# A change to a kernel

A Trainium2 kernel in raw Bass. Each change is traced through the code before it is run; then its result is given, and at the end why.

## The inputs

From the reference program:

~~~python
kernel_name = 'mk_prb_d1_jaxref_r4_b363d1'
_drawn_inputs = setup_inputs
def setup_inputs(seed: int=0):
    np.random.seed(seed)
    _w = jnp.asarray
    def _L0_attn_setup():
        import jax, jax.numpy as jnp
        import numpy as np
        BSZ, L, D, N = (2, 512, 256, 16)
        key = jax.random.key(seed)
        ks = jax.random.split(key, 6)
        x = jax.random.normal(ks[0], (BSZ, L, D), dtype=jnp.float32)
        A = -0.5 - 0.5 * jax.random.uniform(ks[1], (D, N), dtype=jnp.float32)
        s = 1.0 / np.sqrt(D)
        W_delta = jax.random.normal(ks[2], (D, D), dtype=jnp.float32) * s
        delta_bias = jnp.zeros((D,), dtype=jnp.float32)
        W_B = jax.random.normal(ks[3], (D * N, D), dtype=jnp.float32) * s
        W_C = jax.random.normal(ks[4], (D * N, D), dtype=jnp.float32) * s
        return {'x': x, 'A': A, 'W_delta': W_delta, 'delta_bias': delta_bias, 'W_B': W_B, 'W_C': W_C}
    _L0_attn_in = _L0_attn_setup()
    def _L0_ffn_setup():
        import jax, jax.numpy as jnp
        import numpy as np
        E = 8
        K = 2
        D = 256
        P = 1024
        key = jax.random.key(seed)
        ks = jax.random.split(key, 8)
        s = lambda fan_in: 1.0 / np.sqrt(fan_in)
        x = jax.random.normal(ks[0], (2, 512, D), dtype=jnp.float32)
        W1 = jax.random.normal(ks[1], (E, D, P), dtype=jnp.float32) * s(D)
        b1 = jax.random.normal(ks[2], (E, P), dtype=jnp.float32) * 0.01
        W2 = jax.random.normal(ks[3], (E, P, D), dtype=jnp.float32) * s(P)
        b2 = jax.random.normal(ks[4], (E, D), dtype=jnp.float32) * 0.01
        Wr = jax.random.normal(ks[5], (D, E), dtype=jnp.float32) * s(D)
        br = jax.random.normal(ks[6], (E,), dtype=jnp.float32) * 0.01
        return {'x': x, 'W1': W1, 'b1': b1, 'W2': W2, 'b2': b2, 'Wr': Wr, 'br': br}
    _L0_ffn_in = _L0_ffn_setup()
    _d = {'L0_attn_x': _L0_attn_in['x'], 'L0_attn_A': _L0_attn_in['A'], 'L0_attn_W_delta': _L0_attn_in['W_delta'], 'L0_attn_delta_bias': _L0_attn_in['delta_bias'], 'L0_attn_W_B': _L0_attn_in['W_B'], 'L0_attn_W_C': _L0_attn_in['W_C'], 'L0_ffn_W1': _L0_ffn_in['W1'], 'L0_ffn_b1': _L0_ffn_in['b1'], 'L0_ffn_W2': _L0_ffn_in['W2'], 'L0_ffn_b2': _L0_ffn_in['b2'], 'L0_ffn_Wr': _L0_ffn_in['Wr'], 'L0_ffn_br': _L0_ffn_in['br']}
    _x0 = _d['L0_attn_x']
    _d['L0_attn_x'] = jax.random.normal(jax.random.fold_in(jax.random.key(seed), 1), (2, 2048, 256), dtype=_x0.dtype)
    del _x0
    return _d
def setup_inputs(seed=0):
    import zlib
    import numpy as np
    out = dict(_drawn_inputs(seed))
    spreads = {'L0_attn_delta_bias': (0.0, 0.1)}
    factors = {'L0_ffn_b1': 38.052, 'L0_ffn_b2': 25.632, 'L0_ffn_br': 5.714}
    for name, (base, spread) in spreads.items():
        noise = np.random.default_rng([zlib.crc32(name.encode()), seed]).standard_normal(out[name].shape)
        drawn = base * np.exp(spread * noise) if base else spread * noise
        out[name] = jnp.asarray(drawn.astype(out[name].dtype))
    for name, factor in factors.items():
        out[name] = (out[name] * factor).astype(out[name].dtype)
    return out
~~~

## The kernel

This version passes the check below. Parts that the changes do not touch are left out, as marked.

~~~python
from contextlib import ExitStack
import concourse.bass as bass
import concourse.mybir as mybir
from concourse.alu_op_type import AluOpType as ALU
F32 = mybir.dt.float32
F16 = mybir.dt.float16
I32 = mybir.dt.int32
U32 = mybir.dt.uint32
ACT = mybir.ActivationFunctionType
AX = mybir.AxisListType
P = 128
B, L, D = 2, 2048, 256
T = B * L
N = 16
E = 8
F = 1024
KC = D // P
FC = F // P
NT = T // P
CH = 512
CT = CH // P
NCH = T // CH
RCH = L // CH
EPS = 1e-5
WSCALE = 64.0
BT = 256
BS = BT // P
NBLK = 2 * T // BT + E - 1
NSLOT = NBLK * BT
MAXB = T // BT
BIG = 3.0e38
TILES = KC * N
PIECE = 1024
NPIECE = 4
class Chain:
    def __init__(self, eng, sem):
        self.eng, self.sem, self.n = eng, sem, 0
# ... lines 38 to 51 left out
def softplus_parts(nc, act, keep, src, z_ready, z_count, chain, chain_at, taken, ln_done):
# ... lines 53 to 59 left out
    act.wait_ge(chain, chain_at + KC)
    nc.scalar.activation(keep["zt"][:], keep["zt"][:], ACT.Exp, scale=-1.0).then_inc(chain, 1)
    act.wait_ge(chain, chain_at + (KC + 1))
    nc.scalar.activation(keep["zt"][:], keep["zt"][:], ACT.Ln, bias=1.0).then_inc(ln_done, 1)
def prologue(nc, io, keep, banks, ctx):
    def sb(name, shape, dt):
        return ctx.enter_context(nc.sbuf_tensor(name, shape, dt))
    def sem(name):
        return ctx.enter_context(nc.semaphore(name))
    GN = 2
    GW = GN * D
    NG = N // GN
    stB, stC = (keep["yall"][:, m:m + 2].rearrange("p a b c -> p (a b c)").rearrange(
        "p (r c m) -> p r c m", r=2, c=KC) for m in (0, 2))
    xall = keep["xall"]
    xcur = sb("xcur", [P, 2, CT, D], F32)
# ... lines 76 to 86 left out
    ones = sb("ones", [P, P], F16)
    tri = sb("tri", [P, P], F16)
    rev = sb("rev", [P, E], F32)
    thr = sb("thr", [P, MAXB], F32)
    blk = sb("blk", [P, NBLK], F32)
    one_r = sb("one_r", [P, NT * E], F32)
    zero = keep["yall"][:, NCH - 1, 0, 0:D]
    rel, zt, dcur = keep["rel"], keep["zt"], keep["dcur"]
    small_in = sem("small_in")
    wgrp_in = [sem("wgrp_in0"), sem("wgrp_in1")]
    x_in = [sem("x_in0"), sem("x_in1")]
    consts = sem("consts")
    zero_set = sem("zero_set")
    b_hi = sem("b_hi")
    b_lo = sem("b_lo")
    c_hi = sem("c_hi")
    c_lo = sem("c_lo")
    wd_hi = sem("wd_hi")
    wd_lo = sem("wd_lo")
    stat_chain = sem("stat_chain")
    act_chain = sem("act_chain")
    var_ready = sem("var_ready")
    std_ready = sem("std_ready")
    xn_ready = sem("xn_ready")
    xn_kept = sem("xn_kept")
    xt_ready = sem("xt_ready")
    xt_hi = sem("xt_hi")
    xt_lo = sem("xt_lo")
    gap_ready = sem("gap_ready")
    gap_exp = sem("gap_exp")
    cnt_ready = sem("cnt_ready")
    cnt_sum = sem("cnt_sum")
    sc_ready = sem("sc_ready")
    z_ready = sem("z_ready")
    z_chain = sem("z_chain")
    ln_ready = sem("ln_ready")
    delta_ready = sem("delta_ready")
    wb_v = io["WBT"].rearrange("(c p) m -> p c m", p=P)
    wc_v = io["WCT"].rearrange("(c p) m -> p c m", p=P)
    x_v = io["x"].rearrange("b (i p) d -> p b i d", p=P)
    WB = keep["WB"][:].rearrange("p h c n d -> p h c (n d)")
    WC = keep["WC"][:].rearrange("p h c n d -> p h c (n d)")
    xT = keep["xT"]
    def router_sb(name):
        return sb(name, [P, NT, E], F32)
    sc, oh1, oh2, tmp = router_sb("sc"), router_sb("oh1"), router_sb("oh2"), router_sb("tmp")
    mx = sb("mx", [P, 2, NT], F32)
    top = sb("top", [P, NT], F32)
    M = sb("M", [P, E, NT], F32)
    cs = sb("cs", [P, E, NT], F32)
    rowc = sb("rowc", [P, E], F16)
    before = sb("before", [P, E], F32)
# ... lines 139 to 144 left out
    ebf = sb("ebf", [P, NBLK], F32)
    def xt_at(part, kc, i, par, lo=0, n=CH):
        return xT[:, bass.ds(i * 2 + par, 1), part, kc, lo:lo + n].squeeze(1)
    block = ctx.enter_context(nc.Block())
    @block.sync
    def _(sp):
        for b in range(B):
            sp.dma_start(xall[:, b * NT // B:(b + 1) * NT // B, :], x_v[:, b, :, :]).then_inc(x_in[b], 16)
        sp.dma_start(stWd[:], io["WdT"].rearrange("(c p) m -> p c m", p=P)).then_inc(small_in, 16)
        sp.dma_start(stWr[:], io["Wr"].rearrange("(c p) m -> p c m", p=P)).then_inc(small_in, 16)
        sp.dma_start(brb[:], io["br"].partition_broadcast(P)).then_inc(small_in, 16)
        sp.dma_start(keep["A"][:], io["A"].rearrange("(h p) n -> p h n", p=P)).then_inc(small_in, 16)
        sp.dma_start(keep["dbias"][:], io["dbias"]).then_inc(small_in, 16)
        with sp.Fori(0, NG // 2) as i:
            for par in range(2):
                sp.wait_ge(b_lo, i * 2 + (par + 1))
                sp.wait_ge(c_lo, i * 2 + (par + 1))
                at = i * (2 * GW) + par * GW
                sp.dma_start(stB[:, par], wb_v[:, :, bass.ds(at, GW)]).then_inc(wgrp_in[par], 16)
                sp.dma_start(stC[:, par], wc_v[:, :, bass.ds(at, GW)]).then_inc(wgrp_in[par], 16)
        sp.wait_ge(zero_set, 1)
        sp.dma_start(io["xs"].rearrange("(p r) d -> p r d", p=P),
                     zero.unsqueeze(1).broadcast_to([P, NSLOT // P, D])).then_inc(keep["zeros_out"], 16)
    @block.gpsimd
    def _(pool):
        pool.sem_inc(c_lo, 2)
        pool.sem_inc(xn_kept, 2)
        nc.gpsimd.memset(zero, 0.0).then_inc(zero_set, 1)
        nc.gpsimd.memset(ident[:], 0.0)
        nc.gpsimd.memset(tri[:], 1.0)
        nc.gpsimd.memset(ones[:], 1.0)
        nc.gpsimd.memset(one_r[:], 1.0).then_inc(consts, 1)
        pool.wait_ge(consts, 1)
        nc.gpsimd.affine_select(out=ident[:], in_=ident[:], compare_op=ALU.not_equal, fill=1.0, base=0,
                                pattern=[[-1, P]], channel_multiplier=1)
        nc.gpsimd.affine_select(out=tri[:], in_=tri[:], compare_op=ALU.is_gt, fill=0.0, base=0,
                                pattern=[[1, P]], channel_multiplier=-1)
        nc.gpsimd.iota(rev[:], pattern=[[-1, E]], base=E, channel_multiplier=0,
                       allow_small_or_imprecise_dtypes=True)
        nc.gpsimd.iota(thr[:], pattern=[[BT, MAXB]], base=0, channel_multiplier=0,
                       allow_small_or_imprecise_dtypes=True)
        nc.gpsimd.iota(blk[:], pattern=[[1, NBLK]], base=0, channel_multiplier=0,
                       allow_small_or_imprecise_dtypes=True).then_inc(consts, 1)
        with pool.Fori(0, NG // 2) as i:
            for par in range(2):
                pool.wait_ge(xn_ready, i * 2 + (par + 1))
                nc.gpsimd.tensor_copy(xall[:, bass.ds(i * (2 * CT) + par * CT, CT), :], xcur[:, par]).then_inc(xn_kept, 1)
                pool.wait_ge(c_hi, i * 2 + (par + 1))
                at = i * (2 * GW) + par * GW
                nc.gpsimd.tensor_tensor(WC[:, 1, :, bass.ds(at, GW)], stC[:, par], WC[:, 0, :, bass.ds(at, GW)],
                                        ALU.subtract).then_inc(c_lo, 1)
        pool.wait_ge(ln_ready, 1)
        nc.gpsimd.tensor_tensor(dcur[:, 0], rel[:, 0], zt[:, 0], ALU.add).then_inc(delta_ready, 1)
        pool.wait_ge(delta_ready, 1)
    @block.scalar
    def _(act):
        act.wait_ge(small_in, 80)
        nc.scalar.activation(stWd[:], stWd[:], ACT.Copy, scale=WSCALE).then_inc(act_chain, 1)
        nc.scalar.activation(stWr[:], stWr[:], ACT.Copy, scale=WSCALE).then_inc(act_chain, 1)
        act.wait_ge(act_chain, 2)
        nc.scalar.activation(Wd[:, 0], stWd[:], ACT.Copy).then_inc(wd_hi, 1)
        nc.scalar.activation(Wr[:, 0], stWr[:], ACT.Copy).then_inc(wd_hi, 1)
        act.wait_ge(var_ready, 1)
        nc.scalar.activation(va[:], vb[:], ACT.Sqrt).then_inc(std_ready, 1)
        def weight_group(i, par):
            at = i * (2 * GW) + par * GW
            act.wait_ge(wgrp_in[par], i * 32 + 32)
            nc.scalar.activation(stC[:, par], stC[:, par], ACT.Copy, scale=WSCALE).then_inc(act_chain, 1)
            nc.scalar.activation(WB[:, 0, :, bass.ds(at, GW)], stB[:, par], ACT.Copy, scale=WSCALE).then_inc(b_hi, 1)
            act.wait_ge(act_chain, i * 2 + (par + 3))
            nc.scalar.activation(WC[:, 0, :, bass.ds(at, GW)], stC[:, par], ACT.Copy).then_inc(c_hi, 1)
        with act.Fori(0, NCH // 2) as i:
            for par in range(2):
                weight_group(i, par)
                for kc in range(KC):
                    act.wait_ge(xt_ready, i * (2 * KC) + ((par + 2) * KC + kc + 1))
                    nc.scalar.activation(xt_at(0, kc, i, par), banks[par * KC + kc][:], ACT.Copy).then_inc(xt_hi, 1)
        softplus_parts(nc, act, keep, banks[4:6], z_ready, 1, z_chain, 0, None, ln_ready)
        act.wait_ge(gap_ready, 1)
        nc.scalar.activation(keep["w"][:, 1, :], keep["w"][:, 0, :], ACT.Exp).then_inc(gap_exp, 1)
    @block.vector
    def _(dve):
        v = nc.vector
        dve.sem_inc(b_lo, 2)
        dve.sem_inc(xt_lo, 2 * KC)
        for b in range(B):
            dve.wait_ge(x_in[b], 16)
            with dve.Fori(b * (NT // B // 4), (b + 1) * (NT // B // 4)) as i:
                for q in range(4):
                    one = bass.ds(i * 4 + q, 1)
                    v.bn_stats(stats[:, one, :].rearrange("p a b -> p (a b)"),
                               xall[:, one, :].rearrange("p a b -> p (a b)")).then_inc(stat_chain, 1)
        ch = Chain(dve, stat_chain)
        ch.n = NT
# ... lines 239 to 258 left out
        with dve.Fori(0, NCH // 2) as i:
            for par in range(2):
                dve.wait_ge(xn_kept, i * 2 + (par + 1))
                dve.wait_ge(xt_ready, i * (2 * KC) + KC * (par + 1))
                for q in range(CT):
                    t = i * (2 * CT) + (par * CT + q)
                    ins = v.tensor_scalar(xcur[:, par, q, :], xall[:, bass.ds(t, 1), :].rearrange("p a b -> p (a b)"),
                                          mean[:, bass.ds(t, 1)], rstd[:, bass.ds(t, 1)],
                                          ALU.subtract, ALU.mult)
                ins.then_inc(xn_ready, 1)
            for par in range(2):
                at = i * (2 * GW) + par * GW
                dve.wait_ge(b_hi, i * 2 + (par + 1))
                v.scalar_tensor_tensor(WB[:, 1, :, bass.ds(at, GW)], stB[:, par], WSCALE, WB[:, 0, :, bass.ds(at, GW)],
                                       ALU.mult, ALU.subtract).then_inc(b_lo, 1)
                for kc in range(KC):
                    dve.wait_ge(xt_hi, i * (2 * KC) + (par * KC + kc + 1))
# ... lines 276 to 298 left out
        last = cs[:, :, NT - 1]
# ... lines 300 to 321 left out
        ch.run(v.tensor_scalar(keep["eblk"][:], ebf[:], float(E - 1), None, ALU.min))
# ... lines 323 to 327 left out
    def _(pe):
        mm = nc.tensor.matmul
        pe.sem_inc(xt_ready, 2 * KC)
        pe.wait_ge(consts, 2)
        pe.wait_ge(wd_lo, 2)
        with pe.Fori(0, NCH // 2) as i:
            for par in range(2):
                pe.wait_ge(xn_ready, i * 2 + par + 1)
                pe.wait_ge(xt_lo, i * (2 * KC) + KC * (par + 1))
                for kc in range(KC):
                    for q in range(CT):
                        ins = nc.tensor.transpose(banks[par * KC + kc][:, q * P:(q + 1) * P],
                                                  xcur[:, par, q, kc * P:(kc + 1) * P], ident[:])
                    ins.then_inc(xt_ready, 1)
            for par in range(2):
                at = i * (2 * CH) + par * CH
                pe.wait_ge(xt_lo, i * (2 * KC) + (par + 3) * KC)
                for q in range(CT):
                    n = 0
                    for kc in range(KC):
                        for a, b in ((0, 0), (0, 1), (1, 0), (1, 1)):
                            n += 1
                            ins = mm(banks[6][:, bass.ds(i * (2 * CT * E) + (par * CT + q) * E, E)],
                                     xt_at(a, kc, i, par, q * P, P), Wr[:, b, kc, :],
                                     start=(n == 1), stop=(n == 4 * KC))
                ins.then_inc(sc_ready, 1)
        project_z(nc, keep, banks[4:6], 0, z_ready)
        pe.wait_ge(cnt_ready, 1)
        mm(banks[7][:, 0:E], tri[:], rowc[:], start=True, stop=True)
        mm(banks[7][:, E:2 * E], ones[:], rowc[:], start=True, stop=True).then_inc(cnt_sum, 1)
def scan_phase(nc, io, keep, banks, ctx, row):
    split_weights, combine = row == 0, row == 1
    def sb(name, shape, dt):
        return ctx.enter_context(nc.sbuf_tensor(f"{name}_{row}", shape, dt))
    def sem(name):
        return ctx.enter_context(nc.semaphore(f"{name}_{row}"))
    AR = 4
# ... lines 365 to 372 left out
    xT, WB, WC, A = keep["xT"], keep["WB"], keep["WC"], keep["A"]
# ... lines 374 to 389 left out
    U_CR, UX_CR, H_CR, HC_CR, ACC_CR, ST_CR, D_CR = 2, 1, AR, 2, 1, AR, 1
    ACCS = TILES - KC
    Z_AT, Z_LOG, D_NEXT, D_HERE = 3, 6, 20, 2
# ... lines 393 to 401 left out
    if combine:
# ... lines 403 to 405 left out
        xres = sb("xres", [P, 2, CT, D], F32)
        ob = sb("ob", [P, 2, CT, D], F32)
        sidx = sb("sidx", [P, 2, 2, CT], U32)
        ycur_done = sem("ycur_done")
        idx_done = sem("idx_done")
        turned = sem("turned")
        gathered = [sem("gathered0"), sem("gathered1")]
        xres_in = [sem("xres_in0"), sem("xres_in1")]
        o_ready = sem("o_ready")
        o_step = sem("o_step")
        o_used = sem("o_used")
        out_sent = [sem("out_sent0"), sem("out_sent1")]
    STEPS = 2 * CT
    def tile(s):
        return s // N, s % N
    def chunk(t, c):
        return t[:, bass.ds(c + row * RCH, 1)].squeeze(1)
    def group_chunk(c, g, last):
        return NCH - 1 if last and g == 0 else c + 3 * g
    def group_at(c, g, last):
        return c * 2 + (1 - g if last else g)
    def group_tiles(c, g, last):
        return bass.ds(group_chunk(c, g, last) * CT, CT)
    def chunks(eng, body):
        if combine:
            with eng.Fori(0, RCH - 1) as c:
                body(c, False)
            body(RCH - 1, True)
        else:
            with eng.Fori(0, RCH) as c:
                body(c, False)
    PIECES = E * NPIECE // RCH
    EPC = E // RCH
    STRIDE = TILES // PIECES
    def store_piece(sp, c, k):
        ex = c * EPC + k // NPIECE
        sp.wait_ge(p_lo, c * PIECES + (k + 1 + 2))
        sp.dma_start(io["wsplit"][bass.ds(ex, 1), :, k % NPIECE, :, :].rearrange("a p h f -> p (a h) f"),
                     whl[:, k % 2]).then_inc(piece_out[k % 2], 16)
    block = ctx.enter_context(nc.Block())
    @block.sync
    def _(sp):
        if split_weights:
            with sp.Fori(0, RCH) as c:
                for k in range(PIECES):
                    par = k % 2
                    ex = c * EPC + k // NPIECE
                    pc = k % NPIECE
                    sp.wait_ge(p_lo, c * PIECES + (k + 1))
                    if pc < KC:
                        src = io["W1"][bass.ds(ex, 1), pc * P:(pc + 1) * P, :].rearrange("a p f -> p (a f)")
                        sp.dma_start(wst[:, par, :], src).then_inc(piece_in[par], 16)
                    else:
                        fc = (pc - KC) * (FC // 2)
                        src = io["W2"][bass.ds(ex, 1), fc * P:(fc + FC // 2) * P, :]\
                            .rearrange("a (c p) d -> p (a c) d", p=P)
                        sp.dma_start(wst[:, par, :].rearrange("p (c d) -> p c d", d=D), src).then_inc(piece_in[par], 16)
                    if k >= 1:
                        store_piece(sp, c, k - 1)
                store_piece(sp, c, PIECES - 1)
            for par in range(2):
                sp.wait_ge(piece_out[par], (RCH * PIECES // 2 + 1) * 16)
        def body(c, last):
            order = (1, 0) if last else (0, 1)
            for g in order:
                sp.wait_ge(o_used, c * 2 + (g + 1))
                sp.dma_start(xres[:, g], io["x_tok"][:, group_tiles(c, g, last), :]).then_inc(xres_in[g], 16)
            for g in order:
                sp.wait_ge(o_ready, group_at(c, g, last) + 1)
                sp.dma_start(io["out_tok"][:, group_tiles(c, g, last), :], ob[:, g]).then_inc(out_sent[g], 16)
        if combine:
            chunks(sp, body)
            for g in range(2):
                sp.wait_ge(out_sent[g], (RCH + 1) * 16)
    @block.scalar
    def _(act):
        act.sem_inc(state_saved, ST_CR)
        if split_weights:
            act.wait_ge(keep["zeros_out"], 16)
        act.sem_inc(z_taken, KC)
        def save_state(c, s):
            act.wait_ge(h_done, c * TILES + (s + 1 + H_CR))
            nc.scalar.activation(state[:, s:s + 1], hb[:, s % AR, CH - 1:CH], ACT.Copy).then_inc(state_saved, 1)
        def body(c, last):
            for s in range(TILES):
                hf, n = tile(s)
                if n == 0:
                    act.wait_ge(delta_done, c * 2 + (hf + 1))
                act.wait_ge(h_done, c * TILES + (s + 1))
                nc.scalar.activation(aexp[:, s % AR], dcur[:, hf, :], ACT.Exp,
                                     scale=A[:, hf, n:n + 1]).then_inc(a_ready, 1)
                if s >= 3:
                    save_state(c, s - 3)
                if s == Z_LOG and not last:
                    act.wait_ge(delta_done, c * 2 + 2)
                    softplus_parts(nc, act, keep, Ops, z_ready, c + 1, z_chain, c * (KC + 1), z_taken, ln_done)
                if split_weights and s % STRIDE == 1:
                    k = s // STRIDE
                    par = k % 2
                    act.wait_ge(piece_in[par], (c * (PIECES // 2) + (k // 2 + 1)) * 16)
                    nc.scalar.activation(wst[:, par, :], wst[:, par, :], ACT.Copy, scale=WSCALE).then_inc(p_scaled, 1)
                    act.wait_ge(piece_out[par], (c * (PIECES // 2) + (k // 2 + 1)) * 16)
                    act.wait_ge(p_scaled, c * PIECES + (k + 1))
                    nc.scalar.activation(whl[:, par, 0, :], wst[:, par, :], ACT.Copy).then_inc(p_hi, 1)
                if combine and s in (5, 19) and not (last and s == 5):
                    take_y(c, s // 19, last)
            for s in range(TILES - 3, TILES):
                save_state(c, s)
            if last:
                take_y(c, 0, last)
        def take_y(c, g, last):
            act.wait_ge(acc_done, (c + (1 if last and g == 0 else 0)) * ACCS + 1)
            act.wait_ge(turned, group_at(c, g, last) + 1)
            nc.scalar.activation(ycur[:, g], yall[:, bass.ds(group_chunk(c, g, last), 1)].squeeze(1), ACT.Copy,
                                 scale=1.0 / (WSCALE * WSCALE)).then_inc(ycur_done, 1)
        chunks(act, body)
    @block.gpsimd
    def _(pool):
        pool.sem_inc(ux_done, UX_CR)
        pool.sem_inc(delta_done, D_CR)
        if split_weights:
            pool.sem_inc(p_lo, 2)
            pool.sem_inc(piece_out[0], 16)
            pool.sem_inc(piece_out[1], 16)
            pool.wait_ge(keep["zeros_out"], 16)
        if combine:
            pool.sem_inc(out_sent[0], 16)
            pool.sem_inc(out_sent[1], 16)
        def body(c, last, scatter=()):
            pool.wait_ge(ux_done, c * TILES + 1)
            nc.gpsimd.tensor_tensor(x32[:], chunk(xT, c)[:, 0], chunk(xT, c)[:, 1], ALU.add).then_inc(x32_done, 1)
            pool.wait_ge(x32_done, c + 1)
            if combine:
                pool.wait_ge(o_used, c * 2 + 2)
                for g in range(2):
                    ins = nc.gpsimd.tensor_copy(sidx[:, g], keep["slot"][:, :, group_tiles(c, g, last)])
                ins.then_inc(idx_done, 1)
                pool.wait_ge(idx_done, c + 1)
            for s in range(TILES):
                hf, n = tile(s)
                pool.wait_ge(u_done, c * TILES + (s + 1 + U_CR))
                pool.wait_ge(h_done, c * TILES + (s + AR - 1))
                nc.gpsimd.tensor_tensor(uxb[:, s % 2], ub[:, s % 2], x32[:, hf], ALU.mult).then_inc(ux_done, 1)
                if s == D_HERE:
                    pool.wait_ge(a_ready, c * TILES + 1)
                    nc.gpsimd.tensor_tensor(dcur[:, 1], rel[:, 1], zt[:, 1], ALU.add).then_inc(delta_done, 1)
                if s == D_NEXT and not last:
                    pool.wait_ge(a_ready, c * TILES + N)
                    pool.wait_ge(ln_done, c + 1)
                    nc.gpsimd.tensor_tensor(dcur[:, 0], rel[:, 0], zt[:, 0], ALU.add).then_inc(delta_done, 1)
                if split_weights and s % STRIDE == 3:
                    k = s // STRIDE
                    par = k % 2
                    pool.wait_ge(p_hi, c * PIECES + (k + 1))
                    nc.gpsimd.tensor_tensor(whl[:, par, 1, :], wst[:, par, :], whl[:, par, 0, :],
                                            ALU.subtract).then_inc(p_lo, 1)
                for i, k in scatter[s:s + 1]:
                    nc.gpsimd.indirect_dma_start(
                        out=io["xs"], out_offset=bass.IndirectOffsetOnAxis(keep["slot"][:, k, i:i + 1], 0),
                        in_=keep["xall"][:, i, :], in_offset=None).then_inc(keep["scattered"], 16)
                if combine and s < 4 * CT:
                    g, q, k = s // (2 * CT), s % (2 * CT) // 2, s % 2
                    nc.gpsimd.indirect_dma_start(
                        out=gat[:, g, q, k, :], out_offset=None, in_=io["ys"],
                        in_offset=bass.IndirectOffsetOnAxis(sidx[:, g, k, q:q + 1], 0)).then_inc(gathered[g], 16)
        if split_weights:
            todo = [(i, k) for i in range(NT) for k in range(2)]
            straight = len(todo) // TILES
            for c in range(straight):
                body(c, False, todo[c * TILES:(c + 1) * TILES])
            with pool.Fori(straight, RCH) as c:
                body(c, False)
            pool.wait_ge(keep["scattered"], len(todo) * 16)
        else:
            chunks(pool, body)
    @block.vector
    def _(dve):
        v = nc.vector
        dve.sem_inc(u_done, U_CR)
        dve.sem_inc(h_done, H_CR)
        dve.sem_inc(hc_done, HC_CR)
        dve.sem_inc(acc_done, ACC_CR)
        if combine:
            dve.sem_inc(o_used, 2)
            dve.sem_inc(o_step, STEPS)
        v.memset(state[:], 0.0)
        def u_op(c, s):
            dve.wait_ge(a_ready, c * TILES + (s + 1))
            dve.wait_ge(B_ready, c * TILES + (s + 1))
            v.scalar_tensor_tensor(ub[:, s % 2], aexp[:, s % AR], -1.0, Bps[s % 2][:], ALU.add,
                                   ALU.mult).then_inc(u_done, 1)
        def scan_op(c, s):
            dve.wait_ge(ux_done, c * TILES + (s + 1 + UX_CR))
            dve.wait_ge(state_saved, c * TILES + (s + 1))
            v.tensor_tensor_scan(hb[:, s % AR], aexp[:, s % AR], uxb[:, s % 2], state[:, s:s + 1],
                                 ALU.mult, ALU.add).then_inc(h_done, 1)
        def hc_op(c, s):
            hf, n = tile(s)
            dve.wait_ge(C_ready, c * TILES + (s + 1))
            dve.wait_ge(h_done, c * TILES + (s + 1 + H_CR))
            dst = Yps[hf][:] if n == 0 else hcb[:, s % 2]
            v.scalar_tensor_tensor(dst, hb[:, s % AR], keep["rA"][:, hf, n:n + 1], Cps[s % 2][:], ALU.mult,
                                   ALU.mult).then_inc(hc_done, 1)
        def acc_op(c, s):
            hf, n = tile(s)
            if n == 0:
                return
            dve.wait_ge(hc_done, c * TILES + (s + 1 + HC_CR))
            dve.wait_ge(acc_done, c * ACCS + (hf * (N - 1) + n - 1 + ACC_CR))
            dst = chunk(yall, c)[:, hf] if n == N - 1 else Yps[hf][:]
            v.tensor_tensor(dst, Yps[hf][:], hcb[:, s % 2], ALU.add).then_inc(acc_done, 1)
        def out_op(c, g, k, last):
            q = k % CT
            at = group_at(c, g, last)
            tok = bass.ds(group_chunk(c, g, last) * CT + q, 1)
            if k < CT:
                if k == 0:
                    dve.wait_ge(gathered[g], c * (2 * CT * 16) + 2 * CT * 16)
                    dve.wait_ge(out_sent[g], c * 16 + 16)
                    dve.wait_ge(turned, at + 3)
                v.scalar_tensor_tensor(ob[:, g, q], gat[:, g, q, 0], keep["w"][:, 0, tok],
                                       Ops[q // 2][:, q % 2 * D:(q % 2 + 1) * D], ALU.mult, ALU.add).then_inc(o_step, 1)
            elif k < STEPS:
                dve.wait_ge(o_step, at * STEPS + (q + 1 + STEPS))
                v.scalar_tensor_tensor(ob[:, g, q], gat[:, g, q, 1], keep["w"][:, 1, tok], ob[:, g, q],
                                       ALU.mult, ALU.add).then_inc(o_step, 1)
            else:
                dve.wait_ge(xres_in[g], c * 16 + 16)
                dve.wait_ge(o_step, at * STEPS + 2 * STEPS)
                v.tensor_tensor(ob[:, g], ob[:, g], xres[:, g], ALU.add).then_inc(o_ready, 1)
                dve.wait_ge(o_ready, at + 1)
                dve.sem_inc(o_used, 1)
        def body(c, last):
            for s in range(TILES):
                u_op(c, s)
                if s >= 1:
                    scan_op(c, s - 1)
                if s >= 2:
                    acc_op(c, s - 2)
                if s >= 1:
                    hc_op(c, s - 1)
                if combine and not last and 10 <= s <= 10 + STEPS:
                    out_op(c, 0, s - 10, last)
                if combine and s >= 23:
                    out_op(c, 1, s - 23, last)
            scan_op(c, TILES - 1)
            acc_op(c, TILES - 2)
            hc_op(c, TILES - 1)
            acc_op(c, TILES - 1)
            if last:
                for k in range(STEPS + 1):
                    out_op(c, 0, k, last)
        chunks(dve, body)
    @block.tensor
    def _(pe):
        mm = nc.tensor.matmul
        if combine:
            pe.sem_inc(turned, 2)
        def project(bank, W, c, s, done):
            hf, n = tile(s)
            k = 0
            for kc in range(KC):
                for a, b in ((0, 0), (0, 1), (1, 0)):
                    k += 1
                    ins = mm(bank[:], W[:, a, kc, n, hf * P:(hf + 1) * P], chunk(xT, c)[:, b, kc, :],
                             start=(k == 1), stop=(k == 3 * KC))
            ins.then_inc(done, 1)
        def project_c(c, s):
            pe.wait_ge(hc_done, c * TILES + (s + 1))
            project(Cps[s % 2], WC, c, s, C_ready)
        def turn(c, g, last):
            pe.wait_ge(ycur_done, group_at(c, g, last) + 1)
            pe.wait_ge(o_step, group_at(c, g, last) * STEPS + CT)
            pe.wait_ge(z_taken, (c + (0 if last else 1)) * KC + KC)
            for q in range(CT):
                for hf in range(KC):
# ... lines 682 to 685 left out
        def body(c, last):
            for s in range(TILES):
                pe.wait_ge(u_done, c * TILES + (s + 1))
                project(Bps[s % 2], WB, c, s, B_ready)
                if s >= 1:
                    project_c(c, s - 1)
                if s == Z_AT and not last:
                    if combine:
                        pe.wait_ge(o_step, c * (2 * STEPS) + CT)
                    pe.wait_ge(z_taken, c * KC + KC)
                    project_z(nc, keep, Ops, c + (row * RCH + 1), z_ready)
                if combine and s == 8 and not last:
                    turn(c, 0, last)
                if combine and s == 21:
                    turn(c, 1, last)
            project_c(c, TILES - 1)
            if last:
                turn(c, 0, last)
        chunks(pe, body)
def expert_phase(nc, io, keep, banks, ctx):
    def sb(name, shape, dt):
        return ctx.enter_context(nc.sbuf_tensor(name, shape, dt))
    def sem(name):
        return ctx.enter_context(nc.semaphore(name))
# ... lines 710 to 720 left out
    w1_in = [sem("w1_in0"), sem("w1_in1")]
# ... lines 722 to 733 left out
    PAIRS = FC // 2
    xs_v = io["xs"].rearrange("(b s p) d -> p b s d", s=BS, p=P)
    ys_v = io["ys"].rearrange("(b s p) d -> p b s d", s=BS, p=P)
    block = ctx.enter_context(nc.Block())
    @block.sync
    def _(sp):
        def load(b, par):
            ex = sp.value_load(keep["eblk"][0:1, bass.ds(b, 1)], min_val=0, max_val=E - 1)
            sp.wait_ge(T_done, b + 1)
            sp.dma_start(xb[:, par], xs_v[:, bass.ds(b, 1)].rearrange("p b s d -> p (b s) d")).then_inc(xb_in[par], 16)
            sp.wait_ge(H_done, b * PAIRS + PAIRS)
            sp.wait_ge(gelu_done, b * FC + FC)
            sp.dma_start(w1[:, par], io["wsplit"][bass.ds(ex, 1), :, 0:KC].rearrange("a p c h f -> p (a c) h f"))\
                .then_inc(w1_in[par], 16)
            sp.dma_start(b1[:, par], io["b1"][bass.ds(ex, 1)].rearrange("a p c -> p (a c)")).then_inc(w1_in[par], 16)
        def store(b, par):
            sp.wait_ge(y_taken, b + (1 + 2))
            sp.dma_start(ys_v[:, bass.ds(b, 1)].rearrange("p b s d -> p (b s) d"), yo[:, par]).then_inc(y_out[par], 16)
        sp.sem_inc(y_out[0], 16)
        sp.sem_inc(y_out[1], 16)
        sp.wait_ge(keep["scattered"], 2 * NT * 16)
        load(0, 0)
        load(1, 1)
        with sp.Fori(0, NBLK // 2 - 1) as i:
            for par in range(2):
                load(i * 2 + (2 + par), par)
                store(i * 2 + par, par)
        load(NBLK - 1, 0)
        store(NBLK - 3, 0)
        store(NBLK - 2, 1)
        store(NBLK - 1, 0)
        sp.wait_ge(y_out[0], (NBLK // 2 + 2) * 16)
        sp.wait_ge(y_out[1], (NBLK // 2 + 1) * 16)
    @block.gpsimd
    def _(pool):
        def load(b, par):
            ex = pool.value_load(keep["eblk"][0:1, bass.ds(b, 1)], min_val=0, max_val=E - 1)
            pool.wait_ge(y_taken, b + 1)
            pool.dma_start(w2[:, par].rearrange("p c h f d -> p c h (f d)"),
                           io["wsplit"][bass.ds(ex, 1), :, KC:NPIECE].rearrange("a p c h f -> p (a c) h f"))\
                .then_inc(w2_in[par], 16)
            pool.dma_start(b2[:, par], io["b2"][bass.ds(ex, 1), :].broadcast_to([P, D])).then_inc(w2_in[par], 16)
        with pool.Fori(0, NBLK // 2) as i:
            for par in range(2):
                load(i * 2 + par, par)
        load(NBLK - 1, 0)
    @block.tensor
    def _(pe):
        mm = nc.tensor.matmul
# ... lines 783 to 793 left out
        def hidden(b, par, half):
            pe.wait_ge(xlo_done, b + 1 + 2)
            pe.wait_ge(w1_in[par], half * 32 + 32)
            for fc in range(FC):
                if fc % 2 == 0:
# ... lines 799 to 837 left out
    def _(act):
        act.sem_inc(gelu_done, 2 * FC)
        def x_high(b, par):
            act.wait_ge(T_done, b + 1 + 2)
            act.wait_ge(H_done, b * PAIRS + PAIRS)
            nc.scalar.activation(xbt[:, par, 0].rearrange("p c s -> p (c s)"), Tps[par][:], ACT.Copy).then_inc(xhi_done, 1)
        def gelus(b, par, half):
            act.wait_ge(w1_in[par], half * 32 + 32)
            for fc in range(FC):
                if fc % 2 == 0:
                    act.wait_ge(H_done, b * PAIRS + (fc // 2 + 1 + 2 * PAIRS))
                if fc % (FC // 2) == 0:
                    act.wait_ge(hlo_done, b * 2 + (fc // (FC // 2) + 1 + 2))
                nc.scalar.activation(h32[:, fc, :], Hps[fc // 2][:, fc % 2 * BT:(fc % 2 + 1) * BT],
                                     ACT.Gelu_apprx_tanh, bias=b1[:, par, fc:fc + 1],
                                     scale=1.0 / WSCALE).then_inc(gelu_done, 1)
        x_high(0, 0)
        with act.Fori(0, NBLK // 2) as i:
            gelus(i * 2, 0, i)
            x_high(i * 2 + 1, 1)
            gelus(i * 2 + 1, 1, i)
            x_high(i * 2 + 2, 0)
        gelus(NBLK - 1, 0, NBLK // 2)
    @block.vector
    def _(dve):
        v = nc.vector
        dve.sem_inc(xlo_done, 2)
        dve.sem_inc(hlo_done, 4)
        dve.sem_inc(y_taken, 2)
        def x_low(b, par):
            dve.wait_ge(xhi_done, b + 1)
            v.tensor_tensor(xbt[:, par, 1].rearrange("p c s -> p (c s)"), Tps[par][:],
                            xbt[:, par, 0].rearrange("p c s -> p (c s)"), ALU.subtract).then_inc(xlo_done, 1)
        def split_h(b, par):
            dve.wait_ge(Y_done, b + 1)
            for q in range(2):
                fs = slice(q * (FC // 2), (q + 1) * (FC // 2))
                dve.wait_ge(gelu_done, b * FC + ((q + 1) * (FC // 2) + 2 * FC))
                v.tensor_copy(hs[:, par, 0, fs, :], h32[:, fs, :]).then_inc(hhi_done, 1)
                dve.wait_ge(hhi_done, b * 2 + (q + 1))
                v.tensor_tensor(hs[:, par, 1, fs, :], h32[:, fs, :], hs[:, par, 0, fs, :],
                                ALU.subtract).then_inc(hlo_done, 1)
        def take_y(b, par, half):
            dve.wait_ge(Y_done, b + 1 + 2)
            dve.wait_ge(y_out[par], half * 16 + 16)
            v.scalar_tensor_tensor(yo[:, par], Yps[par][:].rearrange("p (s d) -> p s d", d=D), 1.0 / WSCALE,
                                   b2[:, par].unsqueeze(1).broadcast_to([P, BS, D]), ALU.mult,
                                   ALU.add).then_inc(y_taken, 1)
        x_low(0, 0)
        split_h(0, 0)
        x_low(1, 1)
        with dve.Fori(0, NBLK // 2 - 1) as i:
            split_h(i * 2 + 1, 1)
            x_low(i * 2 + 2, 0)
            take_y(i * 2, 0, i)
            split_h(i * 2 + 2, 0)
            x_low(i * 2 + 3, 1)
            take_y(i * 2 + 1, 1, i)
        split_h(NBLK - 2, 1)
        x_low(NBLK - 1, 0)
        take_y(NBLK - 3, 0, NBLK // 2 - 1)
        split_h(NBLK - 1, 0)
        take_y(NBLK - 2, 1, NBLK // 2 - 1)
        take_y(NBLK - 1, 0, NBLK // 2)
def program(nc, io):
    io["xs"] = nc.dram_tensor("xs", [NSLOT, D], F32).ap()
    io["ys"] = nc.dram_tensor("ys", [NSLOT, D], F32).ap()
    io["wsplit"] = nc.dram_tensor("wsplit", [E, P, NPIECE, 2, PIECE], F16).ap()
    io["x_tok"] = io["x"].rearrange("b (i p) d -> p (b i) d", p=P)
    io["out_tok"] = io["out"].rearrange("b (i p) d -> p (b i) d", p=P)
    with ExitStack() as ctx:
        keep = {}
        def kp(name, shape, dt):
            keep[name] = ctx.enter_context(nc.sbuf_tensor(f"k_{name}", shape, dt))
# ... lines 912 to 926 left out
        keep["scattered"] = ctx.enter_context(nc.semaphore("scattered"))
        keep["zeros_out"] = ctx.enter_context(nc.semaphore("zeros_out"))
        banks = [ctx.enter_context(nc.psum_tensor(f"bank{i}", [P, 512], F32)) for i in range(8)]
        with ExitStack() as rows:
            keep["xall"] = rows.enter_context(nc.sbuf_tensor("xall", [P, NT, D], F32))
# ... lines 932 to 939 left out
def kernel(**inputs):
# ... lines 941 to 960 left out
    io = {k: nc.dram_tensor(f"in_{k}", v.shape, mybir.dt.from_np(v.dtype), kind="ExternalInput").ap()
          for k, v in arrays.items()}
    io["out"] = nc.dram_tensor("out", (B, L, D), F32, kind="ExternalOutput").ap()
# ... lines 964 to 967 left out
~~~

## The check

Each version is built for the chip and then run in the instruction-level simulator with its race detector on. The run must end, and the outputs must be finite and agree with the reference within bounds. A version can fail by a data race, a semaphore race, a deadlock, NaN or inf, wrong values, a read of memory that it has not written, or a refusal by the build. The simulator fills memory that was never written with NaN and refuses most reads of bytes that still belong to an earlier tile.

## Change 1, to the kernel above

~~~diff
--- before.py
+++ after.py
@@ -90,11 +90,13 @@
     thr = sb("thr", [P, MAXB], F32)
     blk = sb("blk", [P, NBLK], F32)
     one_r = sb("one_r", [P, NT * E], F32)
+    wscale = sb("wscale", [P, 1], F32)
     zero = keep["yall"][:, NCH - 1, 0, 0:D]
     rel, zt, dcur = keep["rel"], keep["zt"], keep["dcur"]
     small_in = sem("small_in")
     wgrp_in = [sem("wgrp_in0"), sem("wgrp_in1")]
-    x_in = [sem("x_in0"), sem("x_in1")]
+    XP = 4
+    x_in = [sem(f"x_in{k}") for k in range(XP)]
     consts = sem("consts")
     zero_set = sem("zero_set")
     b_hi = sem("b_hi")
@@ -109,6 +111,7 @@
     std_ready = sem("std_ready")
     xn_ready = sem("xn_ready")
     xn_kept = sem("xn_kept")
+    c_scaled = sem("c_scaled")
     xt_ready = sem("xt_ready")
     xt_hi = sem("xt_hi")
     xt_lo = sem("xt_lo")
@@ -123,7 +126,6 @@
     delta_ready = sem("delta_ready")
     wb_v = io["WBT"].rearrange("(c p) m -> p c m", p=P)
     wc_v = io["WCT"].rearrange("(c p) m -> p c m", p=P)
-    x_v = io["x"].rearrange("b (i p) d -> p b i d", p=P)
     WB = keep["WB"][:].rearrange("p h c n d -> p h c (n d)")
     WC = keep["WC"][:].rearrange("p h c n d -> p h c (n d)")
     xT = keep["xT"]
@@ -148,8 +150,9 @@
     block = ctx.enter_context(nc.Block())
     @block.sync
     def _(sp):
-        for b in range(B):
-            sp.dma_start(xall[:, b * NT // B:(b + 1) * NT // B, :], x_v[:, b, :, :]).then_inc(x_in[b], 16)
+        for k in range(XP):
+            tiles = slice(k * NT // XP, (k + 1) * NT // XP)
+            sp.dma_start(xall[:, tiles, :], io["x_tok"][:, tiles, :]).then_inc(x_in[k], 16)
         sp.dma_start(stWd[:], io["WdT"].rearrange("(c p) m -> p c m", p=P)).then_inc(small_in, 16)
         sp.dma_start(stWr[:], io["Wr"].rearrange("(c p) m -> p c m", p=P)).then_inc(small_in, 16)
         sp.dma_start(brb[:], io["br"].partition_broadcast(P)).then_inc(small_in, 16)
@@ -168,11 +171,11 @@
     @block.gpsimd
     def _(pool):
         pool.sem_inc(c_lo, 2)
-        pool.sem_inc(xn_kept, 2)
         nc.gpsimd.memset(zero, 0.0).then_inc(zero_set, 1)
         nc.gpsimd.memset(ident[:], 0.0)
         nc.gpsimd.memset(tri[:], 1.0)
         nc.gpsimd.memset(ones[:], 1.0)
+        nc.gpsimd.memset(wscale[:], WSCALE)
         nc.gpsimd.memset(one_r[:], 1.0).then_inc(consts, 1)
         pool.wait_ge(consts, 1)
         nc.gpsimd.affine_select(out=ident[:], in_=ident[:], compare_op=ALU.not_equal, fill=1.0, base=0,
@@ -187,9 +190,11 @@
                        allow_small_or_imprecise_dtypes=True).then_inc(consts, 1)
         with pool.Fori(0, NG // 2) as i:
             for par in range(2):
-                pool.wait_ge(xn_ready, i * 2 + (par + 1))
-                nc.gpsimd.tensor_copy(xall[:, bass.ds(i * (2 * CT) + par * CT, CT), :], xcur[:, par]).then_inc(xn_kept, 1)
                 pool.wait_ge(c_hi, i * 2 + (par + 1))
+                nc.gpsimd.tensor_tensor(stC[:, par], stC[:, par],
+                                        wscale[:].unsqueeze(2).broadcast_to(list(stC[:, par].shape)),
+                                        ALU.mult).then_inc(c_scaled, 1)
+                pool.wait_ge(c_scaled, i * 2 + (par + 1))
                 at = i * (2 * GW) + par * GW
                 nc.gpsimd.tensor_tensor(WC[:, 1, :, bass.ds(at, GW)], stC[:, par], WC[:, 0, :, bass.ds(at, GW)],
                                         ALU.subtract).then_inc(c_lo, 1)
@@ -209,10 +214,8 @@
         def weight_group(i, par):
             at = i * (2 * GW) + par * GW
             act.wait_ge(wgrp_in[par], i * 32 + 32)
-            nc.scalar.activation(stC[:, par], stC[:, par], ACT.Copy, scale=WSCALE).then_inc(act_chain, 1)
             nc.scalar.activation(WB[:, 0, :, bass.ds(at, GW)], stB[:, par], ACT.Copy, scale=WSCALE).then_inc(b_hi, 1)
-            act.wait_ge(act_chain, i * 2 + (par + 3))
-            nc.scalar.activation(WC[:, 0, :, bass.ds(at, GW)], stC[:, par], ACT.Copy).then_inc(c_hi, 1)
+            nc.scalar.activation(WC[:, 0, :, bass.ds(at, GW)], stC[:, par], ACT.Copy, scale=WSCALE).then_inc(c_hi, 1)
         with act.Fori(0, NCH // 2) as i:
             for par in range(2):
                 weight_group(i, par)
@@ -225,11 +228,12 @@
     @block.vector
     def _(dve):
         v = nc.vector
+        dve.sem_inc(xn_kept, 2)
         dve.sem_inc(b_lo, 2)
         dve.sem_inc(xt_lo, 2 * KC)
-        for b in range(B):
-            dve.wait_ge(x_in[b], 16)
-            with dve.Fori(b * (NT // B // 4), (b + 1) * (NT // B // 4)) as i:
+        for k in range(XP):
+            dve.wait_ge(x_in[k], 16)
+            with dve.Fori(k * NT // XP // 4, (k + 1) * NT // XP // 4) as i:
                 for q in range(4):
                     one = bass.ds(i * 4 + q, 1)
                     v.bn_stats(stats[:, one, :].rearrange("p a b -> p (a b)"),
@@ -266,6 +270,9 @@
                                           mean[:, bass.ds(t, 1)], rstd[:, bass.ds(t, 1)],
                                           ALU.subtract, ALU.mult)
                 ins.then_inc(xn_ready, 1)
+                dve.wait_ge(xn_ready, i * 2 + (par + 1))
+                v.tensor_scalar(xall[:, bass.ds(i * (2 * CT) + par * CT, CT), :], xcur[:, par], 1.0, None,
+                                ALU.mult).then_inc(xn_kept, 1)
             for par in range(2):
                 at = i * (2 * GW) + par * GW
                 dve.wait_ge(b_hi, i * 2 + (par + 1))
@@ -412,8 +419,8 @@
         gathered = [sem("gathered0"), sem("gathered1")]
         xres_in = [sem("xres_in0"), sem("xres_in1")]
         o_ready = sem("o_ready")
+        closing_ready = sem("closing_ready")
         o_step = sem("o_step")
-        o_used = sem("o_used")
         out_sent = [sem("out_sent0"), sem("out_sent1")]
     STEPS = 2 * CT
     def tile(s):
@@ -434,9 +441,13 @@
         else:
             with eng.Fori(0, RCH) as c:
                 body(c, False)
+    def add_x(eng, ops, c, g, last, done):
+        eng.wait_ge(xres_in[g], c * 16 + 16)
+        eng.wait_ge(o_step, group_at(c, g, last) * STEPS + 2 * STEPS)
+        ops.tensor_tensor(ob[:, g], ob[:, g], xres[:, g], ALU.add).then_inc(done, 1)
     PIECES = E * NPIECE // RCH
     EPC = E // RCH
-    STRIDE = TILES // PIECES
+    STRIDE = 3
     def store_piece(sp, c, k):
         ex = c * EPC + k // NPIECE
         sp.wait_ge(p_lo, c * PIECES + (k + 1 + 2))
@@ -468,10 +479,13 @@
         def body(c, last):
             order = (1, 0) if last else (0, 1)
             for g in order:
-                sp.wait_ge(o_used, c * 2 + (g + 1))
+                sp.wait_ge(o_ready, c * 2 + (g + 1))
                 sp.dma_start(xres[:, g], io["x_tok"][:, group_tiles(c, g, last), :]).then_inc(xres_in[g], 16)
             for g in order:
-                sp.wait_ge(o_ready, group_at(c, g, last) + 1)
+                if last and g == 0:
+                    sp.wait_ge(closing_ready, 1)
+                else:
+                    sp.wait_ge(o_ready, group_at(c, g, last) + 3)
                 sp.dma_start(io["out_tok"][:, group_tiles(c, g, last), :], ob[:, g]).then_inc(out_sent[g], 16)
         if combine:
             chunks(sp, body)
@@ -499,7 +513,7 @@
                 if s == Z_LOG and not last:
                     act.wait_ge(delta_done, c * 2 + 2)
                     softplus_parts(nc, act, keep, Ops, z_ready, c + 1, z_chain, c * (KC + 1), z_taken, ln_done)
-                if split_weights and s % STRIDE == 1:
+                if split_weights and s % STRIDE == 1 and s // STRIDE < PIECES:
                     k = s // STRIDE
                     par = k % 2
                     act.wait_ge(piece_in[par], (c * (PIECES // 2) + (k // 2 + 1)) * 16)
@@ -531,12 +545,13 @@
         if combine:
             pool.sem_inc(out_sent[0], 16)
             pool.sem_inc(out_sent[1], 16)
+            pool.sem_inc(o_ready, 2)
         def body(c, last, scatter=()):
             pool.wait_ge(ux_done, c * TILES + 1)
             nc.gpsimd.tensor_tensor(x32[:], chunk(xT, c)[:, 0], chunk(xT, c)[:, 1], ALU.add).then_inc(x32_done, 1)
             pool.wait_ge(x32_done, c + 1)
             if combine:
-                pool.wait_ge(o_used, c * 2 + 2)
+                pool.wait_ge(o_ready, c * 2 + 2)
                 for g in range(2):
                     ins = nc.gpsimd.tensor_copy(sidx[:, g], keep["slot"][:, :, group_tiles(c, g, last)])
                 ins.then_inc(idx_done, 1)
@@ -553,16 +568,20 @@
                     pool.wait_ge(a_ready, c * TILES + N)
                     pool.wait_ge(ln_done, c + 1)
                     nc.gpsimd.tensor_tensor(dcur[:, 0], rel[:, 0], zt[:, 0], ALU.add).then_inc(delta_done, 1)
-                if split_weights and s % STRIDE == 3:
+                if split_weights and s % STRIDE == 2 and s // STRIDE < PIECES:
                     k = s // STRIDE
                     par = k % 2
                     pool.wait_ge(p_hi, c * PIECES + (k + 1))
                     nc.gpsimd.tensor_tensor(whl[:, par, 1, :], wst[:, par, :], whl[:, par, 0, :],
                                             ALU.subtract).then_inc(p_lo, 1)
-                for i, k in scatter[s:s + 1]:
+                for i, k in scatter[s // 2:s // 2 + 1] if s % 2 == 0 else ():
                     nc.gpsimd.indirect_dma_start(
                         out=io["xs"], out_offset=bass.IndirectOffsetOnAxis(keep["slot"][:, k, i:i + 1], 0),
                         in_=keep["xall"][:, i, :], in_offset=None).then_inc(keep["scattered"], 16)
+                if combine and s == 19 and not last:
+                    add_x(pool, nc.gpsimd, c, 0, last, o_ready)
+                if combine and s == 31:
+                    add_x(pool, nc.gpsimd, c, 1, last, o_ready)
                 if combine and s < 4 * CT:
                     g, q, k = s // (2 * CT), s % (2 * CT) // 2, s % 2
                     nc.gpsimd.indirect_dma_start(
@@ -570,11 +589,8 @@
                         in_offset=bass.IndirectOffsetOnAxis(sidx[:, g, k, q:q + 1], 0)).then_inc(gathered[g], 16)
         if split_weights:
             todo = [(i, k) for i in range(NT) for k in range(2)]
-            straight = len(todo) // TILES
-            for c in range(straight):
-                body(c, False, todo[c * TILES:(c + 1) * TILES])
-            with pool.Fori(straight, RCH) as c:
-                body(c, False)
+            for c in range(RCH):
+                body(c, False, todo[c * len(todo) // RCH:(c + 1) * len(todo) // RCH])
             pool.wait_ge(keep["scattered"], len(todo) * 16)
         else:
             chunks(pool, body)
@@ -586,7 +602,6 @@
         dve.sem_inc(hc_done, HC_CR)
         dve.sem_inc(acc_done, ACC_CR)
         if combine:
-            dve.sem_inc(o_used, 2)
             dve.sem_inc(o_step, STEPS)
         v.memset(state[:], 0.0)
         def u_op(c, s):
@@ -630,11 +645,7 @@
                 v.scalar_tensor_tensor(ob[:, g, q], gat[:, g, q, 1], keep["w"][:, 1, tok], ob[:, g, q],
                                        ALU.mult, ALU.add).then_inc(o_step, 1)
             else:
-                dve.wait_ge(xres_in[g], c * 16 + 16)
-                dve.wait_ge(o_step, at * STEPS + 2 * STEPS)
-                v.tensor_tensor(ob[:, g], ob[:, g], xres[:, g], ALU.add).then_inc(o_ready, 1)
-                dve.wait_ge(o_ready, at + 1)
-                dve.sem_inc(o_used, 1)
+                add_x(dve, v, c, g, last, closing_ready)
         def body(c, last):
             for s in range(TILES):
                 u_op(c, s)
@@ -644,10 +655,10 @@
                     acc_op(c, s - 2)
                 if s >= 1:
                     hc_op(c, s - 1)
-                if combine and not last and 10 <= s <= 10 + STEPS:
+                if combine and not last and 10 <= s < 10 + STEPS:
                     out_op(c, 0, s - 10, last)
-                if combine and s >= 23:
-                    out_op(c, 1, s - 23, last)
+                if combine and 22 <= s < 22 + STEPS:
+                    out_op(c, 1, s - 22, last)
             scan_op(c, TILES - 1)
             acc_op(c, TILES - 2)
             hc_op(c, TILES - 1)
@@ -737,10 +748,11 @@
     block = ctx.enter_context(nc.Block())
     @block.sync
     def _(sp):
-        def load(b, par):
-            ex = sp.value_load(keep["eblk"][0:1, bass.ds(b, 1)], min_val=0, max_val=E - 1)
+        def load_slots(b, par):
             sp.wait_ge(T_done, b + 1)
             sp.dma_start(xb[:, par], xs_v[:, bass.ds(b, 1)].rearrange("p b s d -> p (b s) d")).then_inc(xb_in[par], 16)
+        def load_w1(b, par):
+            ex = sp.value_load(keep["eblk"][0:1, bass.ds(b, 1)], min_val=0, max_val=E - 1)
             sp.wait_ge(H_done, b * PAIRS + PAIRS)
             sp.wait_ge(gelu_done, b * FC + FC)
             sp.dma_start(w1[:, par], io["wsplit"][bass.ds(ex, 1), :, 0:KC].rearrange("a p c h f -> p (a c) h f"))\
@@ -752,16 +764,24 @@
         sp.sem_inc(y_out[0], 16)
         sp.sem_inc(y_out[1], 16)
         sp.wait_ge(keep["scattered"], 2 * NT * 16)
-        load(0, 0)
-        load(1, 1)
-        with sp.Fori(0, NBLK // 2 - 1) as i:
-            for par in range(2):
-                load(i * 2 + (2 + par), par)
-                store(i * 2 + par, par)
-        load(NBLK - 1, 0)
-        store(NBLK - 3, 0)
-        store(NBLK - 2, 1)
-        store(NBLK - 1, 0)
+        load_slots(0, 0)
+        load_w1(0, 0)
+        load_slots(1, 1)
+        load_w1(1, 1)
+        load_slots(2, 0)
+        load_w1(2, 0)
+        load_slots(3, 1)
+        with sp.Fori(0, (NBLK - 5) // 2) as i:
+            for m in range(2):
+                load_w1(i * 2 + (m + 3), (m + 1) % 2)
+                load_slots(i * 2 + (m + 4), m)
+                store(i * 2 + m, m)
+        load_w1(NBLK - 2, 1)
+        load_slots(NBLK - 1, 0)
+        store(NBLK - 5, 0)
+        load_w1(NBLK - 1, 0)
+        for b in range(NBLK - 4, NBLK):
+            store(b, b % 2)
         sp.wait_ge(y_out[0], (NBLK // 2 + 2) * 16)
         sp.wait_ge(y_out[1], (NBLK // 2 + 1) * 16)
     @block.gpsimd
@@ -773,6 +793,7 @@
                            io["wsplit"][bass.ds(ex, 1), :, KC:NPIECE].rearrange("a p c h f -> p (a c) h f"))\
                 .then_inc(w2_in[par], 16)
             pool.dma_start(b2[:, par], io["b2"][bass.ds(ex, 1), :].broadcast_to([P, D])).then_inc(w2_in[par], 16)
+        pool.wait_ge(w1_in[0], 32)
         with pool.Fori(0, NBLK // 2) as i:
             for par in range(2):
                 load(i * 2 + par, par)
~~~

### Trace

1. Hunks in order.
 - Prologue names: `wscale` [P,1] F32 is new, `x_in` becomes four semaphores, `c_scaled` is new and `x_v` is gone.
 - SP loads `xall` in four pieces through `io["x_tok"]`.
 - Pool: the `xn_kept` credit is removed, `wscale` is memset, the `xall` copy is removed, and an in-place scale of `stC` is added.
 - ACT: `weight_group` no longer scales `stC`; `WC` high comes straight from `stC` with a scale.
 - DVE: gets the `xn_kept` credit, four `bn_stats` pieces, and the copy of `xcur` back to `xall`.
 - Scan: `o_used` is removed, `closing_ready` and `add_x` are added, `STRIDE` becomes 3, `o_ready` gets two credits and its increments move to Pool, the scatter is spread over four unrolled bodies, and group 1 of `out_op` starts at s=22.
 - Expert: SP `load` splits into `load_slots` and `load_w1` in a new order, and Pool waits on `w1_in[0]`.

2. Loading x. NT=32 and XP=4 give tiles 0:8, 8:16, 16:24, 24:32. `x_tok` is `"b (i p) d -> p (b i) d"`, set in `program` beside the other views; b and i merge because L = 16·P. Each semaphore gets 16 once. The DVE loop `Fori(k * NT // XP // 4, (k + 1) * NT // XP // 4)` runs 0..2, 2..4, 4..6, 6..8, four tiles a trip: tiles 0..31. Piece k=1 covers 8..15, matching its semaphore. `ch.n = NT` still agrees with 32 increments.

3. `xall` copy on DVE. Is xcur reused too early? Credit 2; trip (i,par) waits `xn_kept >= 2i+par+1`. The count after the copy of (i-1,par) is 2+2(i-1)+par+1 = 2i+par+1, so the wait covers it. At i=3, par=1 it needs 8, which is the credit plus copies (0,0) to (2,1).
 The copy reads xcur and overwrites the same xall tiles that the four `tensor_scalar` read. The Trainium skill's VectorE page warns that a DVE read-after-write needs a semaphore. `dve.wait_ge(xn_ready, i * 2 + (par + 1))` supplies it, and the fourth operation's completion in a FIFO engine covers the first three. The form `tensor_scalar(out, in, 1.0, None, ALU.mult)` matches that of `keep["eblk"]`. Multiplying by 1.0 is exact. PE still reads xcur after `xn_ready`, and the next write waits for `xt_ready`. The scatter reads xall only in the next block.

4. stC. ACT reads it raw after `wgrp_in`, writes F16 of 64·stC and raises `c_hi`. Pool waits `c_hi`, multiplies in place, waits `c_scaled` 2i+par+1 (1 on the first trip, 8 on the last), subtracts and raises `c_lo`. Can SP reload before Pool is done? `sp.wait_ge(c_lo, i * 2 + (par + 1))` with credit 2 waits for the same parity one trip earlier, which is the subtract. Shapes: stC[:, par] is [P,2,512], and `wscale` [P,1,1] is broadcast to it. Both inputs and the output are SBUF F32 on Pool, which is legal. `wscale` is written before the `one_r` memset whose `consts` increment Pool awaits, and each Q7 core reads only its own partitions. Values equal the old ones, since 64 is a power of two.
 The removed `act_chain` increments: the printed wait on 2 still gets its two. Lines 239 to 258 and 276 to 298 are left out, so nothing is claimed of them.

5. `o_ready` counting, RCH=4. Pool credits 2, then adds (0,g0)=3, (0,g1)=4, ..., (2,g1)=8, and (3,g1)=9. SP's xres loads at c wait 2c+1 and 2c+2: at c=1, 3 and 4, the adds that last read those xres halves. Last trip: g=1 waits 8, g=0 waits 7; both come from c=2. Stores wait group_at+3: c=0 gives 3 and 4, c=2 gives 7 and 8, and the last g=1 gives group_at 6, so 9. The last g=0 takes `closing_ready` 1 from DVE. No semaphore has increments from two engines, so no value of `o_ready` can be met by DVE.
 Pool's `o_ready >= c*2+2` before sidx implies that both adds of the previous chunk finished, hence `o_step`, hence all gathers read and their sidx used.

6. `add_x` and stalls. At s=19 on Pool, group 0 waits `o_step` 16c+16: credit 8, 16 per chunk, plus eight from DVE at s=10..17. Does Pool's block starve DVE? DVE at 17 needs ux of tile 16, and Pool has already issued 19. Gathers of both groups end at s=15. DVE's s=10 waits on `turned` from PE's s=8 and on ACT's s=5; neither needs Pool beyond s=2.
 At s=31 Pool waits 16c+24 for g=1, supplied at s=22..29. DVE's s=22 waits on `turned` from PE s=21, which itself waits `ycur_done` from ACT s=19; PE's B for tile 22 follows that turn in queue order, so no cycle forms. Last chunk: g=1 needs 6·8+16=64, and 8+48+8=64; closing needs 72, and 64+8=72.
 ob: DVE's k=0 waits `out_sent`, whose store follows the add. The final `out_sent` waits are 80 = 16 credit + 4 stores.

7. STRIDE=3, PIECES=8. ACT works at s=1,4,...,22 and Pool at s=2,5,...,23; the guard `s // STRIDE < PIECES` drops s=25 and later. Could Pool at s=3k+2 wait on an ACT that waits on Pool? ACT at 3k+1 runs `save_state` of tile 3k-2, whose scan needs ux that Pool issued earlier. At s=2 the D_HERE add precedes the `p_hi` wait. At s=20 the D_NEXT add needs `ln_done` from ACT s=6, earlier than the piece at s=19. SP loads piece k after p_lo of k-2 and stores k-1 afterwards; ACT's `piece_out` wait for k needs the store of k-2, issued at step k-1. Counts per chunk remain eight.

8. Scatter. `todo` has 64 entries, 16 per body; even s takes index s//2, 0..15. The conditional covers the whole iterated expression. All 64 are issued, matching `len(todo) * 16` and the expert wait of `2 * NT * 16`. c is a Python integer in all four bodies, as it already was in the first two.

9. Expert SP, NBLK=39. Issue order: S0 W0 S1 W1 S2 W2 S3; the loop has 17 trips: i=0 gives W3 S4 st0 W4 S5 st1; i=8 gives W19 S20 st16 W20 S21 st17; i=16 gives W35 S36 st32 W36 S37 st33. Then W37 S38 st34 W38 st35..38. Every block occurs once, parities are b%2, and the final y_out counts 21·16 and 20·16 hold (20 and 19 stores plus credit).
 Could the order deadlock? W(b+3) awaits hidden(b+1), with W(b+1) already issued; S(b+4) awaits the transpose of b+2, whose slots were issued; store b needs take_y(b), which on DVE follows x_low(b+2), with S(b+2) issued. The PE body is partly left out; the DVE and ACT orders printed give no need beyond these. Reuse guards `T_done` and `H_done`/`gelu_done` are kept per buffer.

10. Pool's `w1_in[0] >= 32`. Block 0 raises it by two DMAs of 16. Could block 2's load fill the count early? W2 waits H_done 12, so hidden(0), which itself waits 32. Only both first DMAs can meet 32. W0 needs no w2, so the wait always ends.

11. Space grows by one [P,1] tile, and semaphores by three net. SP makes seven printed `value_load` calls instead of five.

12. Weighing: no fault was found. The riskiest access is Pool's add into ob beside DVE and the store. It is closed by `eng.wait_ge(o_step, group_at(c, g, last) * STEPS + 2 * STEPS)` before it and the SP wait of group_at+3 after it. The remaining risk lies in left-out PE and prologue lines. The forecast is a pass.

Verdict before the run: it passes the check (chance of passing: 86 in 100).

### Result

The version passed the check.

## Why change 1 passed

A near version failed with a semaphore race:

~~~text
SemaphoreRace: DVE (I-6743) increments semaphore 197:o_ready_1 from 9 to 10 and is not ordered after SP (I-4774)'s wait for it >= 9, which can be met by Pool (I-5625) (incremented it to 9) and also by this update: on hardware the wait may pass after either.
~~~

From that version to this one:

~~~diff
--- before.py
+++ after.py
@@ -420,4 +420,5 @@
         xres_in = [sem("xres_in0"), sem("xres_in1")]
         o_ready = sem("o_ready")
+        closing_ready = sem("closing_ready")
         o_step = sem("o_step")
         out_sent = [sem("out_sent0"), sem("out_sent1")]
@@ -441,8 +442,8 @@
             with eng.Fori(0, RCH) as c:
                 body(c, False)
-    def add_x(eng, ops, c, g, last):
+    def add_x(eng, ops, c, g, last, done):
         eng.wait_ge(xres_in[g], c * 16 + 16)
         eng.wait_ge(o_step, group_at(c, g, last) * STEPS + 2 * STEPS)
-        ops.tensor_tensor(ob[:, g], ob[:, g], xres[:, g], ALU.add).then_inc(o_ready, 1)
+        ops.tensor_tensor(ob[:, g], ob[:, g], xres[:, g], ALU.add).then_inc(done, 1)
     PIECES = E * NPIECE // RCH
     EPC = E // RCH
@@ -482,5 +483,8 @@
                 sp.dma_start(xres[:, g], io["x_tok"][:, group_tiles(c, g, last), :]).then_inc(xres_in[g], 16)
             for g in order:
-                sp.wait_ge(o_ready, group_at(c, g, last) + 3)
+                if last and g == 0:
+                    sp.wait_ge(closing_ready, 1)
+                else:
+                    sp.wait_ge(o_ready, group_at(c, g, last) + 3)
                 sp.dma_start(io["out_tok"][:, group_tiles(c, g, last), :], ob[:, g]).then_inc(out_sent[g], 16)
         if combine:
@@ -576,7 +580,7 @@
                         in_=keep["xall"][:, i, :], in_offset=None).then_inc(keep["scattered"], 16)
                 if combine and s == 19 and not last:
-                    add_x(pool, nc.gpsimd, c, 0, last)
+                    add_x(pool, nc.gpsimd, c, 0, last, o_ready)
                 if combine and s == 31:
-                    add_x(pool, nc.gpsimd, c, 1, last)
+                    add_x(pool, nc.gpsimd, c, 1, last, o_ready)
                 if combine and s < 4 * CT:
                     g, q, k = s // (2 * CT), s % (2 * CT) // 2, s % 2
@@ -642,5 +646,5 @@
                                        ALU.mult, ALU.add).then_inc(o_step, 1)
             else:
-                add_x(dve, v, c, g, last)
+                add_x(dve, v, c, g, last, closing_ready)
         def body(c, last):
             for s in range(TILES):
~~~

The riskiest place is the final residual add, because the change lets two engines run `add_x`: Pool for every group except the last chunk's group 0, and DVE for that one through `out_op`.

`o_ready` starts at 2 by Pool's `pool.sem_inc(o_ready, 2)`. Pool's seven adds bring it to 9. The last group 1 store waits `group_at(c, g, last) + 3` = 6 + 3 = 9, which Pool's seventh add must meet.

In the near version DVE's closing add raised the same `o_ready`. The message shows it: Pool "incremented it to 9", and DVE took it from 9 to 10, not ordered after SP's wait for 9. The message says that update could meet the wait as well. With Pool late, DVE's increment would make 9 and SP could store group 1's `ob` before Pool's add.

Here the closing add gets its own semaphore, `add_x(dve, v, c, g, last, closing_ready)`, and SP waits `sp.wait_ge(closing_ready, 1)` for that one store. `o_ready` is then raised by Pool alone, in sequence. The deciding rule, that a wait must not be reachable through another engine's unordered increment in place of one that the wait counts, comes from the message.

On a chip. No chip run of this version is shown, and a pass in the simulator leaves that open.

The trace in hindsight. The forecast was right. Step 5 decided it: it counts `o_ready` from 2 to 9, finds `closing_ready` separate, and states "No semaphore has increments from two engines, so no value of `o_ready` can be met by DVE". For `o_ready` that holds. As a general sentence it is false: `out_sent` is raised by Pool's `sem_inc` and by SP's DMAs.

Step 11's "semaphores by three net" recounts as two added `x_in`, `c_scaled` and `closing_ready`, less `o_used`: three. Its "seven printed `value_load` calls instead of five" also holds. `load` was called at four printed places (0, 1, loop body unrolled by two, 38), which is five emitted; `load_w1` is emitted for 0, 1, 2, two in the loop, 37 and 38, which is seven. So that count stands.

Step 6's "neither needs Pool beyond s=2" is false for PE's s=8: before the turn, `project_c` of tile 7 waits for `hc_done` of tile 5, whose scan needs Pool's `uxb` of tile 5. That is still well before s=19, so the conclusion of that step stands.

Step 9 rested partly on left-out PE lines; the pass settles that doubt in the simulator.

To carry over. When a change moves some increments of a counted semaphore to another engine, check whether any wait's value could be reached by the other engine's increment when that is ordered neither after the wait nor after the increments the wait counts, and if so, order it or give the odd one out a semaphore of its own.
